# A change to a kernel

A Trainium2 kernel in raw Bass. Each change is traced through the code before it is run; then its result is given, and at the end why.

## The inputs

The reference program's inputs, by name, type and shape:

~~~text
x: float32 [2048, 256]
adj: float32 [2048, 2048]
L0_gnn_W_neigh: float32 [256, 256]
L0_gnn_b_neigh: float32 [256]
L0_gnn_W_self: float32 [256, 256]
L0_gnn_b_self: float32 [256]
L0_ffn_Wg: float32 [256, 8]
L0_ffn_bg: float32 [8]
L0_ffn_W1: float32 [8, 256, 1024]
L0_ffn_b1: float32 [8, 1024]
L0_ffn_W2: float32 [8, 1024, 256]
L0_ffn_b2: float32 [8, 256]
~~~

## The kernel

This version passes the check below. Parts that the changes do not touch are left out, as marked.

~~~python
from contextlib import ExitStack
import concourse.bass as bass
from concourse import mybir
F32 = mybir.dt.float32
F32R = mybir.dt.float32r
BF16 = mybir.dt.bfloat16
I32 = mybir.dt.int32
U32 = mybir.dt.uint32
ALU = mybir.AluOpType
ACT = mybir.ActivationFunctionType
AX = mybir.AxisListType
Rows = bass.IndirectOffsetOnAxis
P = 128
EPS = 1e-5
TOPK = 2
SLOT = 2 * P
NOWHERE = float(1 << 20)
def gnn_moe_kernel(nc, x, adj_t, wn_t, ws_t, b_neigh, b_self, wg, bg, w12, b1_t, b2, out):
    N, D = x.shape
    E, F = b1_t.shape[0], b1_t.shape[1] * b1_t.shape[2]
    T = N // P
    DC = D // P
    FC = F // P
    G1 = D + 2
    HALF = N // 2
    WW = DC * F + FC * D
    WCH = WW // 4
    MAIN = 2 * SLOT
    FIXED = E * (MAIN // SLOT)
    EARLY = 2
    SEEN = T - 5
    FIRST_SLOTS = [(h, e) for h in range(MAIN // SLOT) for e in range(EARLY)]
    MORE = (N + SLOT - MAIN) // P
    OVER = max(min(e * MORE, (TOPK * N + EARLY * SLOT - e * MAIN + e * (P - 1)) // P) for e in range(1, E + 1))
    TURNS = (OVER + 1) // 2
    NS = 2 * TURNS + 2
    RING = 4
    RW = D + 4
    TOKEN, DROP, FIRST = D, D + 1, D + 2
    assert T % RING == 0 and T >= 3 * RING and DC == 2 and FC % 2 == 0 and WCH == F
    CAP = N + SLOT + MAIN
    rows = nc.dram_tensor("rows", (E * CAP, RW), F32, kind="Internal").ap()
    with ExitStack() as ctx:
        def sb(name, shape, dt=F32):
            return ctx.enter_context(nc.sbuf_tensor(name, shape, dt))
        def sem(name):
            return ctx.enter_context(nc.semaphore(name))
        def sems(name, n=2):
            return [sem(f"{name}{j}") for j in range(n)]
        ident = sb("ident", [P, P])
        upper = sb("upper", [P, P], BF16)
        wa = sb("wa", [P, 2, WW // 2], F32R)
        ones = sb("ones", [P, P], BF16)
        iota_e = sb("iota_e", [P, E])
        tokens = sb("tokens", [P, T])
        row_no = sb("row_no", [P, MAIN // P])
        wg_sb = sb("wg_sb", [P, DC, E])
        bg_sb = sb("bg_sb", [P, E])
        bias_n = sb("bias_n", [P, D])
        bias_s = sb("bias_s", [P, D])
        bias = sb("bias", [P, D])
        x_sb = sb("x_sb", [P, T, D])
        self_sb = sb("self_sb", [P, T, D])
        stats = sb("stats", [P, T, 6])
        mv = sb("mv", [P, T, 2])
        ln = sb("ln", [P, 4, T])
        hn = sb("hn", [P, 2, D])
        adj_raw = sb("adj_raw", [P, 2, N])
        split = sb("split", [P, max(4 * WW, T * (G1 + D) + 4 * N)], F32R)
        zt = sb("zt", [P, 4 * D], F32R)
        x1 = sb("x1", [P, 2, D])
        xt = sb("xt", [P, D])
        zr = sb("zr", [P, RING, RW])
        ztf = sb("ztf", [P, D])
        sm = sb("sm", [P, 16])
        lg = sb("lg", [P, E])
        top = sb("top", [P, 2, 8])
        top_i = sb("top_i", [P, 2, 8], U32)
        hot = sb("hot", [P, TOPK, E])
        hot_pos = sb("hot_pos", [P, TOPK, E])
        mask = sb("mask", [P, 2, E], BF16)
        others = sb("others", [P, P], BF16)
        first_rows = sb("first_rows", [P, 2 * E], BF16)
        base0 = sb("base0", [P, E])
        eps = sb("eps", [P, 1])
        warm = sb("warm", [P, 2])
        slot_i = sb("slot_i", [P, RING, TOPK], I32)
# ... lines 88 to 90 left out
        more = sb("more", [P, E, MORE])
# ... lines 92 to 128 left out
        g_lo = split[:, T * G1:T * G1 + T * D].rearrange("p (t c) -> p t c", c=D)
        def adj_split(b, part):
            at = T * (G1 + D) + (2 * b + part) * N
            return split[:, at:at + N]
        def w_half(v, part, layer):
            if v == 0 and layer == 0:
                return wa[:, part, :]
            at = T * (G1 + D) + part * (WW // 2) if v == 0 else (2 * part + layer) * (WW // 2)
            return split[:, at:at + WW // 2]
        def w_chunk(v, part, c):
            return w_half(v, part, c // 2)[:, c % 2 * WCH:c % 2 * WCH + WCH]
        gw_raw = y_c[:].rearrange("p b j d -> p (b j d)").rearrange("p (c f) -> p c f", c=DC)
        gw_hi = h_hi[:, 0:FC // 2, :].rearrange("p a t -> p (a t)").rearrange("p (c f) -> p c f", c=DC)
        gw_lo = h_hi[:, FC // 2:FC, :].rearrange("p a t -> p (a t)").rearrange("p (c f) -> p c f", c=DC)
        both = ctx.enter_context(nc.psum_tensor("both", [P, 2, 512], F32))
        bank = [both[:, j, :] for j in range(2)] + [ctx.enter_context(nc.psum_tensor(f"bank{j}", [P, 512], F32)) for j in range(2, 8)]
        x_in = sems("x_in", 4)
        gw_in, bias_in = sem("gw_in"), sem("bias_in")
        consts = sem("consts")
        ones_ready = sem("ones_ready")
        dve_own = sem("dve_own")
        var_all, std_all = sem("var_all"), sem("std_all")
        gw_split = sem("gw_split")
        hn_ready, ht_ps, ht_hi, ht_lo = sem("hn_ready"), sem("ht_ps"), sem("ht_hi"), sem("ht_lo")
        gs_ps, g_hi_ready, g_done = sem("gs_ps"), sem("g_hi_ready"), sem("g_done")
        adj_in = sems("adj_in")
        adj_hi, adj_lo = sem("adj_hi"), sem("adj_lo")
        acc_done, acc_read = sem("acc_done"), sem("acc_read")
        var_ready, std_ready, z_ready = sem("var_ready"), sem("std_ready"), sem("z_ready")
        x1_out = sems("x1_out")
        zt_r_ps, zt_r_sb, logit_ps = sem("zt_r_ps"), sem("zt_r_sb"), sem("logit_ps")
        mask_ready, rank_ps, slot_ready = sem("mask_ready"), sem("rank_ps"), sem("slot_ready")
        route = sem("route")
        hot_used = sem("hot_used")
        tail_ready = sem("tail_ready")
        row_out = [sems(f"row_out{r}_") for r in range(RING)]
        table_own = sem("table_own")
        table_ready = sem("table_ready")
        fill_ready = sem("fill_ready")
        first_fill, fill_out = sem("first_fill"), sem("fill_out")
        gap_ready, past_ready = sem("gap_ready"), sem("past_ready")
        w_in, b_in, row_in = sems("w_in", 4), sems("b_in"), sems("row_in")
        w_hi_ready, w_lo_ready = sem("w_hi_ready"), sem("w_lo_ready")
# ... lines 172 to 174 left out
        y_ps, y_biased, y_ready = sem("y_ps"), sem("y_biased"), sem("y_ready")
        y_added = sems("y_added")
        kept_ready = sem("kept_ready")
        passed = {e: sem(f"passed_{e}") for e in ("sp", "pool", "dve")}
        NQ = FC // 2
        RELUS = [2 + 6 * (q // 2) + 4 * (q % 2) for q in range(NQ)]
        CHOICE = 4
        LN2 = 8
        def chunked(ap, n):
            return ap if n == SLOT else ap.rearrange("p (c t) -> p c t", t=SLOT)[:, :, 0:n]
        def hidden_bank(s, q):
            return bank[2] if isinstance(s, int) and s == 0 and q == NQ - 1 else bank[2 + q]
        def settle(eng, name):
            eng.sem_inc(passed[name], 1)
        def turns_of(eng):
            eng.wait_ge(table_ready, 1)
            return eng.value_load(turns_i[0:1, 0:1], min_val=0, max_val=TURNS)
        with nc.Block() as block:
            @block.sync
            def _(sp):
                x_v = x.rearrange("(t p) d -> p t d", p=P)
                for j in range(4):
                    sp.dma_start(x_sb[:, 4 * j:4 * j + 4, :], x_v[:, 4 * j:4 * j + 4, :]).then_inc(x_in[j], 16)
                sp.dma_start(gw_raw[:, :, 0:D], wn_t.rearrange("(c p) f -> p c f", p=P)).then_inc(gw_in, 16)
                sp.dma_start(gw_raw[:, :, D:2 * D], ws_t.rearrange("(c p) f -> p c f", p=P)).then_inc(gw_in, 16)
                sp.dma_start(bias_n[:], b_neigh[None, :].to_broadcast([P, D])).then_inc(bias_in, 16)
                sp.dma_start(bias_s[:], b_self[None, :].to_broadcast([P, D])).then_inc(bias_in, 16)
                sp.dma_start(wg_sb[:], wg.rearrange("(c p) e -> p c e", p=P)).then_inc(bias_in, 16)
                sp.dma_start(bg_sb[:], bg[None, :].to_broadcast([P, E])).then_inc(bias_in, 16)
                for b in range(2):
                    sp.dma_start(adj_raw[:, b, :], adj_t[b]).then_inc(adj_in[b], 16)
                for c in range(4):
                    sp.dma_start(w_raw[:, c * WCH:c * WCH + WCH], w12[0][:, c * WCH:c * WCH + WCH]).then_inc(w_in[c], 16)
                for e in range(EARLY):
                    sp.dma_start(b1_sb[:, e, :], b1_t[e]).then_inc(b_in[e], 16)
                    sp.dma_start(b2_sb[:, e, :], b2[e:e + 1, :].to_broadcast([P, D])).then_inc(b_in[e], 16)
                sp.wait_ge(consts, 1)
                for e in range(EARLY):
                    sp.dma_start(rows[e * CAP:e * CAP + MAIN, :].rearrange("(j p) w -> p j w", p=P),
                                 zeros[:, None, :].to_broadcast([P, MAIN // P, RW])).then_inc(first_fill, 16)
                for b in range(2):
                    sp.wait_ge(adj_lo, 2 * b + 2)
                    sp.dma_start(adj_raw[:, b, :], adj_t[2 + b]).then_inc(adj_in[b], 16)
                def store(i, b):
                    sp.wait_ge(z_ready, i + 1)
                    sp.dma_start(out[bass.ds(i * P, P), :], x1[:, b, :]).then_inc(x1_out[b], 16)
                with sp.Fori(0, T // 2 - 2) as k:
                    for b in range(2):
                        store(2 * k + b, b)
                        sp.wait_ge(adj_lo, 4 * k + 2 * b + 6)
                        sp.dma_start(adj_raw[:, b, :], adj_t[bass.ds(2 * k + b + 4, 1)].rearrange("a p n -> (a p) n")).then_inc(adj_in[b], 16)
                def load_rows(b, at, n=SLOT):
                    sp.dma_start(zg[:, b, 0:n // P, :], rows[bass.ds(at, n), :].rearrange("(j p) w -> p j w", p=P)).then_inc(row_in[b], 16)
                def fill_after(e):
                    at = sp.value_load(fill_at[0:1, e:e + 1], min_val=0, max_val=E * CAP - MAIN)
                    sp.dma_start(rows[bass.ds(at, MAIN), :].rearrange("(j p) w -> p j w", p=P),
                                 zeros[:, None, :].to_broadcast([P, MAIN // P, RW])).then_inc(fill_out, 16)
                def load_weights(c, v, e):
                    hold(w_lo_ready, 4 * v - 3 + c)
                    cols = slice(c * WCH, c * WCH + WCH)
                    sp.dma_start(w_raw[:, cols], w12[bass.ds(e, 1)].rearrange("a p n -> (a p) n")[:, cols]).then_inc(w_in[c], 16)
                def load_biases(v, e):
                    sp.dma_start(b1_sb[:, v, :], b1_t[bass.ds(e, 1)].rearrange("a p n -> (a p) n")).then_inc(b_in[v], 16)
                    sp.dma_start(b2_sb[:, v, :], b2[bass.ds(e, 1), :].to_broadcast([P, D])).then_inc(b_in[v], 16)
                def first_row(u):
                    return sp.value_load(tab[0:1, 1, bass.ds(u, 1)], min_val=0, max_val=E * CAP - SLOT)
                def expert(u):
                    return sp.value_load(tab[0:1, 0, bass.ds(u, 1)], min_val=0, max_val=E - 1)
                def hold(s, value):
                    sp.wait_ge(s, value)
                    settle(sp, "sp")
                def rows_free(s):
                    hold(zt_ps, s + 1)
                    hold(kept_ready, s + 1)
                    hold(coef_step, 3 * s + 3)
                def main_rows(s):
                    h, e = FIRST_SLOTS[s] if s < len(FIRST_SLOTS) else (s % 2, s // 2)
                    load_rows(s % 2, e * CAP + h * SLOT)
# ... lines 253 to 286 left out
                for e in range(2, E):
# ... lines 288 to 292 left out
                    load_weights(0, e + 2, coming)
                    sp.wait_ge(fill_out, 16 * (e if e + 1 < E else E))
                    rows_free(2 * e)
                    if e + 1 < E:
# ... lines 297 to 329 left out
            def _(pool):
# ... lines 331 to 350 left out
                pool.iota(row_no[:], [[P, MAIN // P]], base=0, channel_multiplier=1, allow_small_or_imprecise_dtypes=True)
                pool.iota(tokens[:], [[P, T]], base=0, channel_multiplier=1, allow_small_or_imprecise_dtypes=True).then_inc(consts, 1)
                pool.wait_ge(consts, 1)
                pool.affine_select(ident[:], ident[:], [[-1, P]], ALU.not_equal, 1.0, base=0, channel_multiplier=1)
# ... lines 355 to 358 left out
                def scatter(i, r, k):
                    pool.wait_ge(tail_ready, i + 1)
                    pool.wait_ge(slot_ready, i + 1)
                    settle(pool, "pool")
                    for c in range(TOPK):
                        pool.indirect_dma_start(rows, Rows(slot_i[:, r, c:c + 1], 0), zr[:, r, :],
                                                None).then_inc(row_out[r][c], 16)
# ... lines 366 to 370 left out
                def keep(b, n, limit):
                    m = limit.shape[-1]
                    pool.wait_ge(row_in[b], 16 * n)
                    pool.tensor_tensor(kept[:, b, None, 0:m], zg[:, b, None, 0:m, TOKEN].bitcast(I32), limit,
                                       ALU.add).then_inc(kept_ready, 1)
                def add(s, b, n, limit, m=2):
                    for j in range(2):
                        pool.wait_ge(y_added[j], 16 * (s if j < m else FIXED))
                    keep(1 - b, n, limit)
                    pool.wait_ge(kept_ready, s + 1)
                    pool.wait_ge(y_ready, 2 * s + 2)
                    settle(pool, "pool")
                    for j in range(m):
                        pool.indirect_dma_start(out, Rows(kept[:, b, j:j + 1], 0), y_c[:, b, j, :], None,
                                                bounds_check=N - 1, oob_is_err=False,
                                                compute_op=ALU.add).then_inc(y_added[j], 16)
                pool.wait_ge(past_ready, 1)
                keep(0, 1, past[:, 0:1, :])
                for s in range(FIXED):
                    if s == FIXED - 1:
                        turns = turns_of(pool)
                    add(s, s % 2, (s + 1) // 2 + 1, past[:, s + 1:s + 2, :] if s < FIXED - 1 else past_u[:, 0:1, :])
                with pool.Fori(0, TURNS) as k:
                    with pool.If(k < turns):
                        for b in range(2):
                            u = 2 * k + b
                            add(u + FIXED, b, k + b + FIXED // 2 + 1, past_u[:, bass.ds(u + 1, 1), :], 1)
            @block.scalar
            def _(act):
                act.wait_ge(ones_ready, 1)
                act.activation(warm[:, 0:1], ones[:, 0:1], ACT.Sqrt)
                act.wait_ge(gw_in, 32)
                act.activation(gw_hi[:], gw_raw[:], ACT.Copy).then_inc(gw_split, 1)
                act.wait_ge(var_all, 1)
                act.activation(ln[:, 1, :], ln[:, 0, :], ACT.Sqrt).then_inc(std_all, 1)
                def rows_high(i, b):
                    act.wait_ge(ht_ps, i + 1)
                    act.activation(zt[:, 2 * D * b:2 * D * b + D], bank[b][:, 0:D], ACT.Copy).then_inc(ht_hi, 1)
                def features_high(i, b):
                    act.wait_ge(gs_ps, i + 1)
                    act.activation(g_hi[:, bass.ds(i, 1), 0:D], bank[2 + b][:, None, 0:D], ACT.Copy).then_inc(g_hi_ready, 1)
                def high(i, b, half, k):
                    act.wait_ge(adj_in[b], 16 * k + 16)
                    cols = slice(half * HALF, half * HALF + HALF)
                    act.activation(adj_split(b, 0)[:, cols], adj_raw[:, b, cols], ACT.Copy).then_inc(adj_hi, 1)
                rows_high(0, 0)
                with act.Fori(0, T // 2 - 1) as k:
                    for b in range(2):
                        rows_high(2 * k + b + 1, 1 - b)
                        features_high(2 * k + b, b)
                rows_high(T - 1, 1)
                for half, i in enumerate((T - 2, T - 1)):
                    high(0, 0, half, 0)
                    features_high(i, i % 2)
                def root(i):
                    act.wait_ge(var_ready, i + 1)
                    act.activation(sm[:, 4:5], mv[:, 0, 1:2], ACT.Sqrt, bias=eps[:]).then_inc(std_ready, 1)
                def logits_in(i):
                    act.wait_ge(zt_r_ps, i + 1)
                    act.activation(ztf[:], bank[6][:, 0:D], ACT.Copy).then_inc(zt_r_sb, 1)
                def tail(i, r, k):
                    b = r % 2
                    act.wait_ge(mask_ready, i + 1)
                    for c in range(TOPK):
                        act.wait_ge(row_out[r][c], 16 * k)
                    act.activation(zr[:, r, TOKEN:TOKEN + 1].bitcast(I32), tokens[:, bass.ds(i, 1)], ACT.Copy)
                    act.activation(zr[:, r, FIRST:FIRST + 1], top_i[:, b, 0:1], ACT.Copy)
                    act.activation(zr[:, r, DROP:DROP + 1], top[:, b, 0:1], ACT.Identity, scale=-1.0,
                                   bias=top[:, b, 1:2]).then_inc(tail_ready, 1)
                for half in range(2):
                    high(1, 1, half, 0)
                for i in range(2):
# ... lines 443 to 447 left out
                    root(i)
                def turn(i, r, k, tailed=True):
                    act.wait_ge(acc_done, i + 1)
                    high(i + 2, r % 2, 0, 2 * k + r // 2 + 1)
                    logits_in(i - 1)
                    high(i + 2, r % 2, 1, 2 * k + r // 2 + 1)
                    root(i)
                    if tailed:
                        tail(i - 2, (r + 2) % RING, k if r >= 2 else k - 1)
# ... lines 457 to 463 left out
                def high_w(v, c, n):
                    act.wait_ge(w_in[c], 16 * n)
                    act.activation(w_chunk(v, 0, c), w_raw[:, c * WCH:c * WCH + WCH], ACT.Copy).then_inc(w_hi_ready, 1)
                def high_z(s, n):
                    act.wait_ge(zt_ps, s + 1)
                    act.activation(chunked(zt[:, 0:2 * D], n), chunked(bank[6][:], n), ACT.Copy).then_inc(zt_hi_ready, 1)
                def drop(s, b, rows_n, n):
                    act.wait_ge(row_in[b], 16 * rows_n)
                    if not isinstance(s, int) or s >= 1:
                        act.wait_ge(coef_step, 3 * s)
                    act.activation(ex[:, 0:n // P], zg[:, b, 0:n // P, DROP], ACT.Exp).then_inc(ex_ready, 1)
                def relu(s, q, v, n):
                    act.wait_ge(hid_ps, NQ * s + q + 1)
                    if not isinstance(s, int) or s > 0 or q >= 2:
                        act.wait_ge(hid_lo, NQ * s + q - 1)
                    for c in range(2):
                        source = hidden_bank(s, q)[:, c * SLOT:c * SLOT + n]
                        bias = b1_sb[:, v, 2 * q + c:2 * q + c + 1]
                        act.activation(h_raw[:, q % 2, c * SLOT:c * SLOT + n], source, ACT.Relu, bias=bias).then_inc(hid_relu, 1)
                        if q % 2:
                            act.activation(h_hi[:, 2 * q + c, 0:n], source, ACT.Relu, bias=bias).then_inc(hid_relu, 1)
                def slot(s, b, v, rows_n, biases_n, chunks, weights_n, n=SLOT):
                    drop(s, b, rows_n, n)
# ... lines 487 to 497 left out
                def results(s, b, m):
                    act.wait_ge(y_biased, s + 1)
                    act.wait_ge(coef_step, 3 * s + 3)
                    if not isinstance(s, int) or s >= 2:
                        act.wait_ge(y_added[0], 16 * s - 16)
                        act.wait_ge(y_added[1], 16 * s - 16 if m == 2 else 16 * FIXED)
                    for j in range(m):
                        act.activation(y_c[:, b, j, :], y_b[:, j * D:j * D + D], ACT.Copy,
                                       scale=coef[:, b, j:j + 1]).then_inc(y_ready, 2 // m)
                def pair(k):
                    for v in range(2):
                        for h in range(2):
                            slot(4 * k + 2 * v + h, h, v, 2 * k + v + 1, k + 1, (2 * h, 2 * h + 1), 2 * k + v + 2)
# ... lines 511 to 536 left out
                high_w(1, 2, 2)
                high_w(1, 3, 2)
                slot(1, 1, 1, 1, 1, (), 0)
                slot(2, 0, 0, 2, 1, (), 0)
                slot(3, 1, 1, 2, 1, (0, 1, 2, 3), 3)
                with act.Fori(1, E // 2) as k:
                    pair(k)
                results(FIXED - 1, 1, 2)
                turns = turns_of(act)
                with act.Fori(0, TURNS) as k:
                    with act.If(k < turns):
                        for b in range(2):
                            slot(2 * k + b + FIXED, b, b, k + FIXED // 2 + 1, k + E // 2 + 1, (0, 1, 2, 3), 2 * k + b + E + 2, P)
                        results(2 * k + FIXED + 1, 1, 1)
            @block.vector
            def _(dve):
                own = [0]
                def link(ins):
                    own[0] += 1
                    ins.then_inc(dve_own, 1)
                    dve.wait_ge(dve_own, own[0])
                for j in range(4):
                    dve.wait_ge(x_in[j], 16)
                    for t in range(4 * j, 4 * j + 4):
                        last = dve.bn_stats(stats[:, t, :], x_sb[:, t, :])
                    if j > 0:
                        for t in range(4 * j - 4, 4 * j):
                            dve.bn_aggr(mv[:, t, :], stats[:, t, :])
                    link(last)
                for t in range(T - 4, T):
                    last = dve.bn_aggr(mv[:, t, :], stats[:, t, :])
                link(last)
                dve.tensor_scalar(ln[:, 0, :], mv[:, :, 1], EPS, None, ALU.add).then_inc(var_all, 1)
                dve.wait_ge(std_all, 1)
                link(dve.reciprocal(ln[:, 1, :], ln[:, 1, :]))
                link(dve.tensor_tensor(ln[:, 2, :], ln[:, 0, :], ln[:, 1, :], ALU.mult))
                link(dve.tensor_tensor(ln[:, 2, :], ln[:, 2, :], ln[:, 1, :], ALU.mult))
                link(dve.tensor_scalar(ln[:, 2, :], ln[:, 2, :], -0.5, 1.5, ALU.mult, ALU.add))
                link(dve.tensor_tensor(ln[:, 3, :], ln[:, 1, :], ln[:, 2, :], ALU.mult))
                def normed(i, b):
                    dve.tensor_scalar(hn[:, b, None, :], x_sb[:, bass.ds(i, 1), :], mv[:, bass.ds(i, 1), 0], ln[:, 3, bass.ds(i, 1)],
                                      ALU.subtract, ALU.mult).then_inc(hn_ready, 1)
                normed(0, 0)
                normed(1, 1)
                dve.wait_ge(gw_split, 1)
                dve.tensor_tensor(gw_lo[:], gw_raw[:], gw_hi[:], ALU.subtract).then_inc(gw_split, 1)
                dve.wait_ge(bias_in, 64)
                link(dve.tensor_tensor(bias[:], bias_n[:], bias_s[:], ALU.add))
                def rows_low(i, b, more=True):
                    dve.wait_ge(ht_hi, i + 1)
                    dve.tensor_tensor(zt[:, 2 * D * b + D:2 * D * b + 2 * D], bank[b][:, 0:D], zt[:, 2 * D * b:2 * D * b + D],
                                      ALU.subtract).then_inc(ht_lo, 1)
                    if more:
                        normed(i + 2, b)
                def features(i, b):
                    dve.wait_ge(g_hi_ready, i + 1)
                    dve.tensor_tensor(g_lo[:, bass.ds(i, 1), :], bank[2 + b][:, None, 0:D], g_hi[:, bass.ds(i, 1), 0:D],
                                      ALU.subtract)
                    dve.tensor_tensor(self_sb[:, bass.ds(i, 1), :], bank[2 + b][:, None, D:2 * D], bias[:, None, :],
                                      ALU.add).then_inc(g_done, 1)
                def low(i, b, half, k):
                    dve.wait_ge(adj_hi, 2 * i + half + 1)
                    cols = slice(half * HALF, half * HALF + HALF)
                    dve.tensor_tensor(adj_split(b, 1)[:, cols], adj_raw[:, b, cols], adj_split(b, 0)[:, cols],
                                      ALU.subtract).then_inc(adj_lo, 1)
                rows_low(0, 0)
                with dve.Fori(0, T // 2 - 2) as k:
                    for b in range(2):
                        rows_low(2 * k + b + 1, 1 - b)
                        features(2 * k + b, b)
                for i in range(T - 4, T):
                    if i + 1 < T:
                        rows_low(i + 1, (i + 1) % 2, more=i + 3 < T)
                    features(i, i % 2)
                    if i == T - 2:
                        low(0, 0, 0, 0)
                first = own[0]
                low(0, 0, 1, 0)
                for half in range(2):
                    low(1, 1, half, 0)
                dve.wait_ge(g_done, T)
                dve.wait_ge(consts, 2)
                def pick(i, b, step):
                    if step > 0:
                        dve.wait_ge(route, CHOICE * i + step)
                    if step == 0:
                        dve.wait_ge(logit_ps, i + 1)
                        dve.tensor_tensor(lg[:], bank[7][:, 0:E], bg_sb[:], ALU.add).then_inc(route, 1)
                    if step == 1:
                        if not isinstance(i, int) or i >= 2:
                            dve.wait_ge(tail_ready, i - 1)
                        settle(dve, "dve")
                        dve.max(top[:, b, :], lg[:]).then_inc(route, 1)
                    if step == 2:
                        settle(dve, "dve")
                        dve.max_index(top_i[:, b, :], top[:, b, :], lg[:]).then_inc(route, 1)
# ... lines 633 to 635 left out
                    if step == 4:
                        dve.tensor_tensor(mask[:, b, :], hot[:, 0, :], hot[:, 1, :], ALU.add).then_inc(mask_ready, 1)
                tn = [0]
                def tlink(ins):
                    tn[0] += 1
                    ins.then_inc(table_own, 1)
                    dve.wait_ge(table_own, tn[0])
                def place(i, r, k, step):
                    if step == 0:
                        dve.wait_ge(rank_ps, i + 1)
                        if isinstance(i, int) and i == SEEN - 1:
                            tlink(dve.tensor_copy(seen[:], bank[5][:, E:E + EARLY]))
                            tlink(dve.tensor_scalar(soon[:], seen[:], float(SLOT), None, ALU.min))
                            dve.tensor_scalar(gap[0:1, 0:EARLY], soon[0:1, :], -1.0, float(SLOT), ALU.mult, ALU.add).then_inc(gap_ready, 1)
                        dve.tensor_tensor(hot_pos[:], hot[:], bank[5][:, None, 0:E].to_broadcast([P, TOPK, E]),
                                          ALU.mult).then_inc(hot_used, 1)
                    if step == 1:
                        if not isinstance(i, int) or i >= RING:
# ... lines 654 to 656 left out
                        with nc.allow_low_precision(reason="row numbers, exact in float32 and as integers"):
                            dve.tensor_reduce(slot_i[:, r, :], hot_pos[:], AX.X, ALU.add).then_inc(slot_ready, 1)
                def turn(i, r, k4, choose=True, placed=True, lows=True):
                    b, k = r % 2, 2 * k4 + r // 2
                    def after(n, plain=False):
                        dve.wait_ge(dve_own, LN2 * i + first + n)
                        if plain:
                            settle(dve, "dve")
                    def placing(step):
                        place(i - 3, (r + 1) % RING, k4 if r == 3 else k4 - 1, step)
                    dve.wait_ge(acc_done, i + 1)
                    dve.tensor_scalar(sm[:, 0:1], bank[b][:, D:D + 1], EPS, None, ALU.add).then_inc(dve_own, 1)
                    if placed:
                        placing(0)
                    after(1)
                    dve.reciprocal(sm[:, 1:2], sm[:, 0:1]).then_inc(dve_own, 1)
                    if choose:
                        pick(i - 2, b, 0)
                    after(2)
                    dve.scalar_tensor_tensor(out=xt[:, None, :], in0=bank[b][:, None, 0:D], scalar=sm[:, 1:2],
                                             in1=self_sb[:, bass.ds(i, 1), :], op0=ALU.mult, op1=ALU.add).then_inc(acc_read, 1)
                    if placed:
                        placing(1)
# ... lines 680 to 683 left out
                    dve.scalar_tensor_tensor(out=x1[:, b, None, :], in0=xt[:, None, :], scalar=0.0, in1=x_sb[:, bass.ds(i, 1), :],
                                             op0=ALU.max, op1=ALU.add).then_inc(dve_own, 1)
                    if choose:
                        pick(i - 2, b, 2)
# ... lines 688 to 691 left out
                    after(3)
                    dve.bn_stats(stats[:, 0, :], x1[:, b, :]).then_inc(dve_own, 1)
                    if choose:
                        pick(i - 2, b, 3)
                    after(4, plain=True)
                    dve.bn_aggr(mv[:, 0, :], stats[:, 0, :]).then_inc(var_ready, 1)
                    if choose:
                        pick(i - 2, b, 4)
# ... lines 700 to 703 left out
                    dve.wait_ge(std_ready, i + 1)
                    dve.reciprocal(sm[:, 5:6], sm[:, 4:5]).then_inc(dve_own, 1)
                    after(5)
                    dve.scalar_tensor_tensor(out=sm[:, 6:7], in0=sm[:, 5:6], scalar=-0.5, in1=sm[:, 5:6],
                                             op0=ALU.mult, op1=ALU.mult).then_inc(dve_own, 1)
                    after(6)
                    dve.scalar_tensor_tensor(out=sm[:, 7:8], in0=mv[:, 0, 1:2], scalar=EPS, in1=sm[:, 6:7],
                                             op0=ALU.add, op1=ALU.mult).then_inc(dve_own, 1)
                    after(7)
                    dve.scalar_tensor_tensor(out=sm[:, 8:9], in0=sm[:, 7:8], scalar=1.5, in1=sm[:, 5:6],
                                             op0=ALU.add, op1=ALU.mult).then_inc(dve_own, 1)
                    after(8)
                    if not isinstance(i, int) or i >= RING:
                        for c in range(TOPK):
                            dve.wait_ge(row_out[r][c], 16 * k4)
                    dve.tensor_scalar(zr[:, r, 0:D], x1[:, b, :], mv[:, 0, 0:1], sm[:, 8:9], ALU.subtract,
                                      ALU.mult).then_inc(z_ready, 1)
                for i in range(RING):
                    turn(i, i, 0, choose=i >= 2, placed=i >= 3)
# ... lines 723 to 725 left out
                def counts():
# ... lines 727 to 736 left out
                    tlink(dve.tensor_tensor(past_f[:, 2 * EARLY:FIXED, :].rearrange("p (e h) j -> p e (h j)", h=2),
                                            row_no[:, None, :].to_broadcast([P, E - EARLY, MAIN // P]),
                                            cnt[:, EARLY:E, None].to_broadcast([P, E - EARLY, MAIN // P]), ALU.is_ge))
                    dve.tensor_scalar(past[:], past_f[:], NOWHERE, None, ALU.mult).then_inc(past_ready, 1)
                def units():
                    def over(ap):
                        return ap[:, None, :].to_broadcast([P, NS, E])
# ... lines 744 to 769 left out
                    dve.tensor_copy(tab[:, 1, :], tab_f[:, 5, :])
                    dve.tensor_scalar(past_u[:, :, 0], past_uf[:], NOWHERE, None, ALU.mult).then_inc(table_ready, 1)
                def low_w(v, c, w):
                    dve.wait_ge(w_hi_ready, 4 * w + c + 1)
                    dve.tensor_tensor(w_chunk(v, 1, c), w_raw[:, c * WCH:c * WCH + WCH], w_chunk(v, 0, c),
                                      ALU.subtract).then_inc(w_lo_ready, 1)
                def low_z(s, n):
                    dve.wait_ge(zt_hi_ready, s + 1)
                    dve.tensor_tensor(chunked(zt[:, 2 * D:4 * D], n), chunked(bank[6][:], n), chunked(zt[:, 0:2 * D], n),
                                      ALU.subtract).then_inc(zt_lo_ready, 1)
                def coefs(s, b, expert, n):
                    m = n // P
                    dve.wait_ge(ex_ready, s + 1)
                    if not isinstance(s, int) or s >= 2:
                        dve.wait_ge(y_ready, 2 * s - 2)
                    dve.scalar_tensor_tensor(out=num[:, 0:m], in0=zg[:, b, 0:m, FIRST], scalar=expert, in1=ex[:, 0:m],
                                             op0=ALU.is_equal, op1=ALU.max)
                    dve.tensor_scalar(den[:, 0:m], ex[:, 0:m], 1.0, None, ALU.add).then_inc(coef_step, 1)
                    dve.wait_ge(coef_step, 3 * s + 1)
                    dve.reciprocal(den[:, 0:m], den[:, 0:m]).then_inc(coef_step, 1)
                    dve.wait_ge(coef_step, 3 * s + 2)
                    dve.tensor_tensor(coef[:, b, 0:m], den[:, 0:m], num[:, 0:m], ALU.mult).then_inc(coef_step, 1)
                def hidden(s, q, n):
                    dve.wait_ge(hid_relu, RELUS[-1] * s + RELUS[q])
                    raw = chunked(h_raw[:, q % 2, :], n)
                    hi, lo = (chunked(h[:, 2 * q:2 * q + 2, :].rearrange("p a t -> p (a t)"), n) for h in (h_hi, h_lo))
                    if q % 2 == 0:
                        dve.tensor_copy(hi, raw).then_inc(hid_hi, 1)
                        dve.wait_ge(hid_hi, NQ // 2 * s + q // 2 + 1)
                    dve.tensor_tensor(lo, raw, hi, ALU.subtract).then_inc(hid_lo, 1)
                def biased(s, v, n):
                    m = n // P
                    dve.wait_ge(y_ps, s + 1)
                    if not isinstance(s, int) or s >= 1:
                        dve.wait_ge(y_ready, 2 * s)
                    dve.tensor_tensor(y_b[:, 0:m * D].rearrange("p (j d) -> p j d", j=m), both[:, 0:m, 0:D],
                                      b2_sb[:, v, None, :].to_broadcast([P, m, D]), ALU.add).then_inc(y_biased, 1)
                def slot(s, b, v, chunks, w, expert, n=SLOT):
                    coefs(s, b, expert, n)
                    for c in chunks[0:1]:
                        low_w(1 - v, c, w)
                    for q in range(NQ):
                        hidden(s, q, n)
                    low_z(s + 1, n)
                    for c in chunks[1:]:
                        low_w(1 - v, c, w)
                    if isinstance(s, int) and s == 1:
                        units()
                    biased(s, v, n)
                def pair(k):
                    for v in range(2):
                        for h in range(2):
                            slot(4 * k + 2 * v + h, h, v, (2 * h, 2 * h + 1), 2 * k + v + 1, iota_e[:, bass.ds(2 * k + v, 1)])
# ... lines 823 to 828 left out
                def placed(i):
                    for step in range(2):
                        place(i, i % RING, i // RING, step)
                def picked(i):
                    for step in range(5):
                        pick(i, i % 2, step)
# ... lines 835 to 863 left out
            def _(pe):
                pe.wait_ge(consts, 2)
                def rows_t(i, b):
                    pe.wait_ge(hn_ready, i + 1)
                    if not isinstance(i, int) or i >= 2:
                        pe.wait_ge(ht_lo, i - 1)
                    for c in range(DC):
                        last = pe.transpose(bank[b][:, c * P:c * P + P], hn[:, b, c * P:c * P + P], ident[:])
                    last.then_inc(ht_ps, 1)
                def products(out_ap, terms):
                    for n, (o, w, m) in enumerate(terms):
                        last = pe.matmul(o, w, m, start=(n == 0), stop=(n == len(terms) - 1), skip_group_check=True)
                    return last
                def features(i, b):
                    pe.wait_ge(ht_lo, i + 1)
                    if not isinstance(i, int) or i >= 2:
                        pe.wait_ge(g_done, i - 1)
                    hi, lo = zt[:, 2 * D * b:2 * D * b + D], zt[:, 2 * D * b + D:2 * D * b + 2 * D]
                    terms = []
                    for c in range(DC):
                        cc = slice(c * P, c * P + P)
                        terms += [(bank[2 + b][:], hi[:, cc], gw_hi[:, c, :]), (bank[2 + b][:], hi[:, cc], gw_lo[:, c, :]),
                                  (bank[2 + b][:], lo[:, cc], gw_hi[:, c, :])]
                    products(None, terms).then_inc(gs_ps, 1)
                rows_t(0, 0)
                rows_t(1, 1)
                pe.wait_ge(gw_split, 2)
                for i in range(2):
                    features(i, i)
# ... lines 893 to 899 left out
                def aggregate(b, j0, j1):
                    hi, lo = adj_split(b, 0), adj_split(b, 1)
                    for j in range(j0, j1):
                        jj = slice(j * P, j * P + P)
                        pe.matmul(bank[b][:, 0:G1], hi[:, jj], g_hi[:, j, :], start=(j == 0), stop=False, skip_group_check=True)
                        pe.matmul(bank[b][:, 0:D], hi[:, jj], g_lo[:, j, :], start=False, stop=False, skip_group_check=True)
                        last = pe.matmul(bank[b][:, 0:G1], lo[:, jj], g_hi[:, j, :], start=False, stop=(j == T - 1),
                                         skip_group_check=True)
                    return last
                def transpose_z(i, r):
                    pe.wait_ge(z_ready, i + 1)
                    if not isinstance(i, int) or i >= 1:
                        pe.wait_ge(zt_r_sb, i)
                    for c in range(DC):
                        last = pe.transpose(bank[6][:, c * P:c * P + P], zr[:, r, c * P:c * P + P], ident[:])
                    last.then_inc(zt_r_ps, 1)
                def logits(i):
                    pe.wait_ge(zt_r_sb, i + 1)
                    if not isinstance(i, int) or i >= 1:
                        pe.wait_ge(route, CHOICE * i - CHOICE + 1)
                    for c in range(DC):
                        last = pe.matmul(bank[7][:, 0:E], ztf[:, c * P:c * P + P], wg_sb[:, c, :], start=(c == 0), stop=(c == DC - 1))
                    last.then_inc(logit_ps, 1)
                def ranks(i, b):
                    if isinstance(i, int) and i == 0:
# ... lines 925 to 933 left out
                    pe.matmul(bank[5][:, 0:E], upper[:], mask[:, b, :], start=False, stop=True,
                              skip_group_check=True).then_inc(rank_ps, 1)
                def transpose_slot(s, b, n, m=2):
                    pe.wait_ge(row_in[b], 16 * n)
                    if not isinstance(s, int) or s >= 1:
                        pe.wait_ge(zt_lo_ready, s)
                    for j in range(m):
                        for c in range(DC):
                            last = pe.transpose(bank[6][:, c * SLOT + j * P:c * SLOT + j * P + P], zg[:, b, j, c * P:c * P + P], ident[:])
                    last.then_inc(zt_ps, 1)
                def tile(i, r, back=3, first=False):
                    b = r % 2
# ... lines 946 to 973 left out
                def hidden(s, q, v, n):
                    z_hi, z_lo = zt[:, 0:2 * D], zt[:, 2 * D:4 * D]
                    w_hi, w_lo = w_half(v, 0, 0), w_half(v, 1, 0)
                    for c in range(2):
                        o = hidden_bank(s, q)[:, c * SLOT:c * SLOT + n]
                        terms = []
                        for d in range(DC):
                            f = slice(d * F + (2 * q + c) * P, d * F + (2 * q + c) * P + P)
                            t = slice(d * SLOT, d * SLOT + n)
                            terms += [(o, w_hi[:, f], z_hi[:, t]), (o, w_hi[:, f], z_lo[:, t]), (o, w_lo[:, f], z_hi[:, t])]
                        last = products(o, terms)
                    last.then_inc(hid_ps, 1)
                def second(s, c, v, n):
                    w_hi, w_lo = w_half(v, 0, 1), w_half(v, 1, 1)
                    if c % 2 == 0:
                        pe.wait_ge(hid_lo, NQ * s + c // 2 + 1)
                    d = slice(c * D, c * D + D)
                    for j in range(n // P):
                        o = bank[j][:, 0:D]
                        t = slice(j * P, j * P + P)
                        pe.matmul(o, h_hi[:, c, t], w_hi[:, d], start=(c == 0), stop=False, skip_group_check=True)
                        pe.matmul(o, h_hi[:, c, t], w_lo[:, d], start=False, stop=False, skip_group_check=True)
                        last = pe.matmul(o, h_lo[:, c, t], w_hi[:, d], start=False, stop=(c == FC - 1), skip_group_check=True)
                    return last
# ... lines 998 to 1012 left out
                for c in range(FC):
# ... lines 1014 to 1017 left out
                    last = second(0, c, 0, SLOT)
                last.then_inc(y_ps, 1)
                ranks(T - 1, 1)
                pe.wait_ge(hot_used, T)
                pe.matmul(bank[5][:, 0:E], others[:], mask[:, 1, :], start=False, stop=True,
                          skip_group_check=True).then_inc(rank_ps, 1)
                def slot(s, b, v, w, next_rows, n=SLOT):
                    pe.wait_ge(zt_lo_ready, s + 1)
# ... lines 1026 to 1040 left out
                def pair(k):
                    for v in range(2):
                        for h in range(2):
                            slot(4 * k + 2 * v + h, h, v, 2 * k + v, 2 * k + v + h + 1)
# ... lines 1045 to 1054 left out
def kernel(x, adj, L0_gnn_W_neigh, L0_gnn_b_neigh, L0_gnn_W_self, L0_gnn_b_self, L0_ffn_Wg, L0_ffn_bg,
# ... lines 1056 to 1078 left out
    for name, a in arrays.items():
        arrays[name] = a = np.ascontiguousarray(a)
        args[name] = nc.dram_tensor(name, a.shape, mybir.dt.from_np(a.dtype), kind="ExternalInput").ap()
    out = nc.dram_tensor("out", x.shape, F32, kind="ExternalOutput").ap()
# ... lines 1083 to 1085 left out
~~~

## The check

Each version is built for the chip and then run in the instruction-level simulator with its race detector on. The run must end, and the outputs must be finite and agree with the reference within bounds. A version can fail by a data race, a semaphore race, a deadlock, NaN or inf, wrong values, a read of memory that it has not written, or a refusal by the build. The simulator fills memory that was never written with NaN and refuses most reads of bytes that still belong to an earlier tile.

## Change 1, to the kernel above

~~~diff
--- before.py
+++ after.py
@@ -63,7 +63,7 @@
         self_sb = sb("self_sb", [P, T, D])
         stats = sb("stats", [P, T, 6])
         mv = sb("mv", [P, T, 2])
-        ln = sb("ln", [P, 4, T])
+        ln = sb("ln", [P, 6, T])
         hn = sb("hn", [P, 2, D])
         adj_raw = sb("adj_raw", [P, 2, N])
         split = sb("split", [P, max(4 * WW, T * (G1 + D) + 4 * N)], F32R)
@@ -147,7 +147,7 @@
         consts = sem("consts")
         ones_ready = sem("ones_ready")
         dve_own = sem("dve_own")
-        var_all, std_all = sem("var_all"), sem("std_all")
+        var_all, std_all, ln_ready = sem("var_all"), sem("std_all"), sem("ln_ready")
         gw_split = sem("gw_split")
         hn_ready, ht_ps, ht_hi, ht_lo = sem("hn_ready"), sem("ht_ps"), sem("ht_hi"), sem("ht_lo")
         gs_ps, g_hi_ready, g_done = sem("gs_ps"), sem("g_hi_ready"), sem("g_done")
@@ -193,10 +193,13 @@
             @block.sync
             def _(sp):
                 x_v = x.rearrange("(t p) d -> p t d", p=P)
-                for j in range(4):
+                def load_x(j):
                     sp.dma_start(x_sb[:, 4 * j:4 * j + 4, :], x_v[:, 4 * j:4 * j + 4, :]).then_inc(x_in[j], 16)
+                load_x(0)
                 sp.dma_start(gw_raw[:, :, 0:D], wn_t.rearrange("(c p) f -> p c f", p=P)).then_inc(gw_in, 16)
                 sp.dma_start(gw_raw[:, :, D:2 * D], ws_t.rearrange("(c p) f -> p c f", p=P)).then_inc(gw_in, 16)
+                for j in range(1, 4):
+                    load_x(j)
                 sp.dma_start(bias_n[:], b_neigh[None, :].to_broadcast([P, D])).then_inc(bias_in, 16)
                 sp.dma_start(bias_s[:], b_self[None, :].to_broadcast([P, D])).then_inc(bias_in, 16)
                 sp.dma_start(wg_sb[:], wg.rearrange("(c p) e -> p c e", p=P)).then_inc(bias_in, 16)
@@ -399,10 +402,17 @@
             def _(act):
                 act.wait_ge(ones_ready, 1)
                 act.activation(warm[:, 0:1], ones[:, 0:1], ACT.Sqrt)
+                def root_of(j):
+                    act.wait_ge(var_all, j + 1)
+                    act.activation(ln[:, 1, 4 * j:4 * j + 4], ln[:, 0, 4 * j:4 * j + 4], ACT.Sqrt).then_inc(std_all, 1)
+                def normed(i):
+                    if i % 4 == 0:
+                        act.wait_ge(ln_ready, i // 4 + 1)
+                    act.activation(hn[:, i % 2, None, :], x_sb[:, i:i + 1, :], ACT.Identity, scale=ln[:, 4, i:i + 1],
+                                   bias=ln[:, 5, i:i + 1]).then_inc(hn_ready, 1)
+                root_of(0)
                 act.wait_ge(gw_in, 32)
                 act.activation(gw_hi[:], gw_raw[:], ACT.Copy).then_inc(gw_split, 1)
-                act.wait_ge(var_all, 1)
-                act.activation(ln[:, 1, :], ln[:, 0, :], ACT.Sqrt).then_inc(std_all, 1)
                 def rows_high(i, b):
                     act.wait_ge(ht_ps, i + 1)
                     act.activation(zt[:, 2 * D * b:2 * D * b + D], bank[b][:, 0:D], ACT.Copy).then_inc(ht_hi, 1)
@@ -413,11 +423,18 @@
                     act.wait_ge(adj_in[b], 16 * k + 16)
                     cols = slice(half * HALF, half * HALF + HALF)
                     act.activation(adj_split(b, 0)[:, cols], adj_raw[:, b, cols], ACT.Copy).then_inc(adj_hi, 1)
+                normed(0)
+                normed(1)
                 rows_high(0, 0)
-                with act.Fori(0, T // 2 - 1) as k:
-                    for b in range(2):
-                        rows_high(2 * k + b + 1, 1 - b)
-                        features_high(2 * k + b, b)
+                normed(2)
+                root_of(1)
+                for i in range(T - 2):
+                    rows_high(i + 1, 1 - i % 2)
+                    if i + 3 < T:
+                        normed(i + 3)
+                    features_high(i, i % 2)
+                    if i in (3, 7):
+                        root_of(i // 4 + 2)
                 rows_high(T - 1, 1)
                 for half, i in enumerate((T - 2, T - 1)):
                     high(0, 0, half, 0)
@@ -555,39 +572,30 @@
                     own[0] += 1
                     ins.then_inc(dve_own, 1)
                     dve.wait_ge(dve_own, own[0])
-                for j in range(4):
-                    dve.wait_ge(x_in[j], 16)
-                    for t in range(4 * j, 4 * j + 4):
-                        last = dve.bn_stats(stats[:, t, :], x_sb[:, t, :])
-                    if j > 0:
-                        for t in range(4 * j - 4, 4 * j):
-                            dve.bn_aggr(mv[:, t, :], stats[:, t, :])
-                    link(last)
-                for t in range(T - 4, T):
+                def moments(t):
+                    if t % 4 == 0:
+                        dve.wait_ge(x_in[t // 4], 16)
+                    link(dve.bn_stats(stats[:, t, :], x_sb[:, t, :]))
                     last = dve.bn_aggr(mv[:, t, :], stats[:, t, :])
-                link(last)
-                dve.tensor_scalar(ln[:, 0, :], mv[:, :, 1], EPS, None, ALU.add).then_inc(var_all, 1)
-                dve.wait_ge(std_all, 1)
-                link(dve.reciprocal(ln[:, 1, :], ln[:, 1, :]))
-                link(dve.tensor_tensor(ln[:, 2, :], ln[:, 0, :], ln[:, 1, :], ALU.mult))
-                link(dve.tensor_tensor(ln[:, 2, :], ln[:, 2, :], ln[:, 1, :], ALU.mult))
-                link(dve.tensor_scalar(ln[:, 2, :], ln[:, 2, :], -0.5, 1.5, ALU.mult, ALU.add))
-                link(dve.tensor_tensor(ln[:, 3, :], ln[:, 1, :], ln[:, 2, :], ALU.mult))
-                def normed(i, b):
-                    dve.tensor_scalar(hn[:, b, None, :], x_sb[:, bass.ds(i, 1), :], mv[:, bass.ds(i, 1), 0], ln[:, 3, bass.ds(i, 1)],
-                                      ALU.subtract, ALU.mult).then_inc(hn_ready, 1)
-                normed(0, 0)
-                normed(1, 1)
-                dve.wait_ge(gw_split, 1)
-                dve.tensor_tensor(gw_lo[:], gw_raw[:], gw_hi[:], ALU.subtract).then_inc(gw_split, 1)
-                dve.wait_ge(bias_in, 64)
-                link(dve.tensor_tensor(bias[:], bias_n[:], bias_s[:], ALU.add))
-                def rows_low(i, b, more=True):
+                    if t % 4 == 3:
+                        link(last)
+                        q = slice(t - 3, t + 1)
+                        dve.tensor_scalar(ln[:, 0, q], mv[:, q, 1], EPS, None, ALU.add).then_inc(var_all, 1)
+                def norms(j):
+                    q = slice(4 * j, 4 * j + 4)
+                    dve.wait_ge(std_all, j + 1)
+                    link(dve.reciprocal(ln[:, 1, q], ln[:, 1, q]))
+                    link(dve.scalar_tensor_tensor(out=ln[:, 2, q], in0=ln[:, 1, q], scalar=-0.5, in1=ln[:, 1, q],
+                                                  op0=ALU.mult, op1=ALU.mult))
+                    link(dve.tensor_tensor(ln[:, 3, q], ln[:, 2, q], ln[:, 0, q], ALU.mult))
+                    link(dve.scalar_tensor_tensor(out=ln[:, 4, q], in0=ln[:, 3, q], scalar=1.5, in1=ln[:, 1, q],
+                                                  op0=ALU.add, op1=ALU.mult))
+                    dve.scalar_tensor_tensor(out=ln[:, 5, q], in0=mv[:, q, 0], scalar=-1.0, in1=ln[:, 4, q],
+                                             op0=ALU.mult, op1=ALU.mult).then_inc(ln_ready, 1)
+                def rows_low(i, b):
                     dve.wait_ge(ht_hi, i + 1)
                     dve.tensor_tensor(zt[:, 2 * D * b + D:2 * D * b + 2 * D], bank[b][:, 0:D], zt[:, 2 * D * b:2 * D * b + D],
                                       ALU.subtract).then_inc(ht_lo, 1)
-                    if more:
-                        normed(i + 2, b)
                 def features(i, b):
                     dve.wait_ge(g_hi_ready, i + 1)
                     dve.tensor_tensor(g_lo[:, bass.ds(i, 1), :], bank[2 + b][:, None, 0:D], g_hi[:, bass.ds(i, 1), 0:D],
@@ -599,15 +607,28 @@
                     cols = slice(half * HALF, half * HALF + HALF)
                     dve.tensor_tensor(adj_split(b, 1)[:, cols], adj_raw[:, b, cols], adj_split(b, 0)[:, cols],
                                       ALU.subtract).then_inc(adj_lo, 1)
+                for t in range(4):
+                    moments(t)
+                norms(0)
+                dve.wait_ge(gw_split, 1)
+                dve.tensor_tensor(gw_lo[:], gw_raw[:], gw_hi[:], ALU.subtract).then_inc(gw_split, 1)
+                moments(4)
+                moments(5)
                 rows_low(0, 0)
-                with dve.Fori(0, T // 2 - 2) as k:
-                    for b in range(2):
-                        rows_low(2 * k + b + 1, 1 - b)
-                        features(2 * k + b, b)
-                for i in range(T - 4, T):
-                    if i + 1 < T:
-                        rows_low(i + 1, (i + 1) % 2, more=i + 3 < T)
+                moments(6)
+                moments(7)
+                dve.wait_ge(bias_in, 64)
+                link(dve.tensor_tensor(bias[:], bias_n[:], bias_s[:], ALU.add))
+                rows_low(1, 1)
+                norms(1)
+                for i in range(T):
+                    if i in (4, 8):
+                        norms(i // 4 + 1)
                     features(i, i % 2)
+                    if i < T // 2:
+                        moments(i + T // 2)
+                    if i + 2 < T:
+                        rows_low(i + 2, i % 2)
                     if i == T - 2:
                         low(0, 0, 0, 0)
                 first = own[0]
~~~

### Trace

1. Hunks in order.
 - `ln` grows from 4 to 6 planes of T floats.
 - A semaphore `ln_ready` is added.
 - SP: `load_x(0)`, then the two `gw_raw` loads, then `load_x(1..3)`. `x_in[0..3]` and `gw_in` are touched.
 - ACT: `root_of(j)` (`var_all`, `std_all`, `ln` planes 0 and 1 by quarter) and `normed(i)` (`hn`, `x_sb`, `ln` planes 4 and 5, `ln_ready`, `hn_ready`). The rolled loop becomes `for i in range(T - 2)`.
 - DVE: statistics, Newton step and `normed` become `moments(t)` and `norms(j)`. `rows_low` loses its `normed`.
 - DVE schedule: one unrolled `for i in range(T)`; `first = own[0]` stays after it.

2. Sizes. Four x loads of four tiles fill `x_sb`, so T = 16, T // 2 = 8, D = 256. `ln` grows by 2·16·4 = 128 bytes per partition, too little for a sum, and the total cannot be formed. One more semaphore is added to a list short of the 256 on the core, of which some are reserved.

3. SP. Each `x_in[j]` still gets one increment of 16 and `gw_in` two, awaited as 32. No SP wait lies among these loads. Order between DMAs is not relied on, because each consumer waits for the full count.

4. Formula. `norms` gives plane 1 = r, plane 2 = -0.5·r², plane 3 = -0.5·r²·v, plane 4 = (plane 3 + 1.5)·r, plane 5 = -mean·plane 4. The activation is `func(scale * in + bias)`, so `hn = x·rstd - mean·rstd`. The removed code gave (x - mean)·r·(1.5 - 0.5·v·r²). They agree up to rounding.

5. Does DVE read its own results too early? `moments(t)` links `bn_stats` (increment `dve_own`, then wait) before `bn_aggr`. The aggregates of t = 0..2 carry no increment. The `bn_stats` link of the next tile, and for t = 3 `link(last)`, come before the variance `tensor_scalar`; the Trainium skill's PSUM page calls the VectorE queue strict FIFO, so the wait on the last covers the earlier ones. In `norms`, every intermediate is linked. Plane 0 comes from an unlinked `tensor_scalar`, but that one increments `var_all`, `root_of` waits for it, and DVE waits for `std_all`. Closed.

6. First reads by ACT. `normed(0)` waits for `ln_ready` 1, incremented by the plane 5 write; plane 4 was linked before it. `x_sb` tiles 0..3 are ordered through DVE's `dve.wait_ge(x_in[t // 4], 16)` earlier in the same chain. Tiles 4j..4j+3 follow `ln_ready` j+1, at i = 4, 8, 12. `normed(5)` has no wait of its own but follows `normed(4)` on ACT, whose wait has passed. Operands: `[P,1,256]` out and in, two `[P,1]` fp32 SBUF pointers; ScalarE takes scale and bias as per-partition operands.

7. Is `hn` overwritten while PE transposes it? `normed(i)` writes `hn[i % 2]`, last read by `rows_t(i - 2)`, which increments `ht_ps` to i-1. `normed(2)` follows `rows_high(0)`, which waited for `ht_ps` 1. In the loop `normed(i + 3)` follows `rows_high(i + 1)`, which waited for i+2; tile i+1's transpose is exactly the last reader. At i = 12 this is `normed(15)`; i = 13 issues none. Total `hn_ready` is 16, all from ACT. Closed by `act.wait_ge(ht_ps, i + 1)`.

8. `zt` reuse. `rows_high(i + 1)` overwrites the half used by `features(i - 1)` on PE; the preceding ACT trip ran `features_high(i - 1)`, which waited for `gs_ps` i. On DVE, `rows_low(i + 2)` waits for `ht_hi` i+3, which ACT gives only after `features_high(i)`. PE's last read is over in both cases.

9. PSUM. `rows_low(i)` reads `bank[i % 2]` after ACT's `ht_hi`, and `rows_t(i + 2)` waits for `ht_lo` i+1. `features_high` and `features` read `bank[2 + b]` in sequence through `g_hi_ready`, and PE waits for `g_done` i-1 in `features`. Concurrent ACT and DVE reads hit another bank. Closed.

10. Deadlock, opening trips. DVE: `moments(0..3)`, `var_all` 1, wait `std_all` 1. ACT's first wait after the warm-up is `var_all` 1, so `root_of(0)` runs, DVE finishes `norms(0)`, and ACT copies `gw_hi` (`gw_split` 1). DVE's `gw_lo` makes it 2. ACT does `normed(0)`, `normed(1)`, `rows_high(0)`; `ht_hi` = 1 frees `rows_low(0)`. ACT then does `normed(2)` and waits in `root_of(1)` for `var_all` 2. DVE reaches that through `moments(4..7)`; only `rows_low(0)` lies between, and it has its input. Next DVE waits `ht_hi` 2, given by ACT's `rows_high(1)` after `root_of(1)`. `norms(1)` finds `std_all` 2.

11. Middle trips. ACT i = 1: `normed(4)` waits `ln_ready` 2; DVE's `norms(1)` needs only `ht_hi` 2, already given. ACT i = 3: `features_high(3)` gives `g_hi_ready` 4, then `root_of(2)` waits `var_all` 3. DVE trip 3 runs `features(3)`, then `moments(11)`, giving `var_all` 3, before `rows_low(5)` waits for ACT's trip 4. Then `norms(2)` at trip 4 finds `std_all` 3, and ACT's `normed(8)` at i = 5 gets `ln_ready` 3. The same at i = 7: `moments(15)` gives `var_all` 4, `norms(3)` at trip 8, `normed(12)` at ACT i = 9. No cycle.

12. Does PE's steady order, partly left out, matter? The DVE order of the shared steps was `rows_low(i+1)`, `features(i)`; the new order is `rows_low(0)`, `rows_low(1)`, `features(0)`, `rows_low(2)`, `features(1)`: the same sequence. ACT keeps `rows_high(i+1)`, `features_high(i)`. `normed(i+2)` was issued in ACT's trip before (`normed(2)` before the loop), so `rows_t(i+2)`, needing `hn_ready` i+3, has it before ACT waits for `features(i)`. Either placement of `rows_t` on PE is served.

13. Last trips. ACT's range(14) ends at `rows_high(14)` and `features_high(13)`, then `rows_high(15)`. DVE trip 13 takes `ht_hi` 16 for `rows_low(15)`; trip 14 takes `g_hi_ready` 15 after ACT's first `high`, then `low` with `adj_hi` 1. Trip 15 ends with `g_done` 16. `high` waits only on `adj_in`.

14. Link count. Moments give 16 + 4, norms 16, bias 1: 37 before `first`. `first = own[0]` is read after all of them, and `LN2 * i + first + n` follows it. All links sit in unrolled Python code, so the count is true. `turn` is partly left out, but its printed waits on `dve_own` are relative to `first`.

15. Later users. `turn` overwrites `stats[:, 0]` and `mv[:, 0]`. Their earlier readers are DVE operations far behind several `dve_own` waits; ACT's `normed` reads `ln`, not `mv`. `bias` is linked before `features(0)`. Sqrt and Identity are both ACT functions the kernel already issues, and table loads are placed by the compiler.

16. Weighing. No fault found. The riskiest new access is ACT's write of `hn[i % 2]` against PE's transpose, closed by the `ht_ps` wait in `rows_high`; next is the `root_of` handshake, closed by `moments` preceding `rows_low` on DVE. The forecast is a pass.

Verdict before the run: it passes the check (chance of passing: 90 in 100).

### Result

The version passed the check. It also gave the right result on a Trainium2 chip.

## Why change 1 passed

A near version deadlocked:

~~~text
DeadlockException: Deadlock detected!
simulate(): machine quiescent with 29 timeline(s) still parked — deadlock:
  core 0 I-1316: parked on SemWait { wait: SyncWait { sync_type: semaphore, id: 109, ant_name: Some("var_all"), wait_mode: sem_ge_imm, wait_value: Some(3), wait_reg: None }, receive_overhead_ns: 8 }
  core 0 I-2290: parked on SemWait { wait: SyncWait { sync_type: semaphore, id: 115, ant_name: Some("ht_hi"), wait_mode: sem_ge_imm, wait_value: Some(7), wait_reg: None }, receive_overhead_ns: 7 }
[cut]
~~~

From that version to this one:

~~~diff
--- before.py
+++ after.py
@@ -434,6 +434,6 @@
                         normed(i + 3)
                     features_high(i, i % 2)
-                    if i in (4, 8):
-                        root_of(i // 4 + 1)
+                    if i in (3, 7):
+                        root_of(i // 4 + 2)
                 rows_high(T - 1, 1)
                 for half, i in enumerate((T - 2, T - 1)):
@@ -623,11 +623,11 @@
                 norms(1)
                 for i in range(T):
+                    if i in (4, 8):
+                        norms(i // 4 + 1)
                     features(i, i % 2)
+                    if i < T // 2:
+                        moments(i + T // 2)
                     if i + 2 < T:
                         rows_low(i + 2, i % 2)
-                    if 0 < i < 5 or 5 < i < 9:
-                        moments(i + 7 if i < 5 else i + 6)
-                    if i in (5, 9):
-                        norms(i // 4 + 1)
                     if i == T - 2:
                         low(0, 0, 0, 0)
~~~

The engines run fixed streams, so each wait must be met by something the other engine issues without first needing what follows that wait. This rule comes from the code.

The place most easily broken is `root_of(2)`, which waits for `var_all` 3, given after `moments(11)`. ACT runs it at the end of trip 3. DVE trip 3 runs `features(3)`, then `moments(i + T // 2)` with tile 11, and only then `rows_low(5)`, which waits for `ht_hi` 6 from ACT trip 4. `norms(2)` opens DVE trip 4, and `normed(8)` needs its `ln_ready` 3 only in ACT trip 5. The next group repeats this with `moments(15)` before `rows_low(9)`.

In the near version ACT called `root_of(2)` at the end of trip 4. DVE trip 4 ran `rows_low(6)` before `moments(11)`. `rows_low(6)` waits for `ht_hi` 7, from `rows_high(6)` in ACT trip 5, behind the parked `root_of(2)`. The message names both waits: `var_all` at 3 and `ht_hi` at 7. Placing `moments` ahead of `rows_low` breaks the cycle; by the code, the ACT edit alone would not. The DVE edit also mends a second fault that the run did not reach: the near version's `moments` calls in the loop cover tiles 8 to 14 only, so `var_all` would have stopped at 3 and `root_of(3)` would have waited for 4 for ever. Neither edit by itself was run.

The trace in hindsight. Step 11 decided it: it sets `moments(11)` "before `rows_low(5)` waits for ACT's trip 4", the order whose reverse deadlocked. The link count recounts to 20 + 16 + 1 = 37. Step 12 argues about PE lines partly left out, and step 14 about a `turn` partly left out; neither guesses their content. The simulator pass settles for this check that the unseen PE order fits and that the `hn` reuse of step 7 holds; the chip run gave the right result separately. Step 16 ranks `hn` above the `root_of` handshake, and the near version broke at the handshake.

To carry over. When a change interleaves stages of two engines in unrolled loops, take each new cross-engine wait at its trip and check that the producer's stream reaches its increment before any wait on something the consumer issues after that wait.
